# A change to a kernel

A Trainium2 kernel in raw Bass. Each change is traced through the code before it is run; then its result is given, and at the end why.

## The inputs

From the reference program:

~~~python
kernel_name = 'mk_conv_preact_d2_conv_nhwc512_r2_6c1608'
~~~

The reference program's inputs, by name, type and shape:

~~~text
x: float32 [8, 32, 32, 256]
L0_conv_qkv_w: float32 [768, 256]
L0_conv_qkv_b: float32 [768]
L0_conv_bias_table: float32 [225, 16]
L1_conv_W: float32 [256, 256]
L1_conv_b: float32 [256]
~~~

## The kernel

This version passes the check below. Parts that the changes do not touch are left out, as marked.

~~~python
# ... lines 1 to 13 stand in the diff
    D = C // HEADS
    HALVES = C // 128
    WROWS = HEIGHT // WIN
    WCOLS = WIDTH // WIN
    ROWS = SAMPLES * WROWS
    PAIRS = ROWS * 2
    ROWTOK = WCOLS * WS
    QUADS = 4
    QK_SCALE = float(D) ** -0.5
    TAU = 2.0
    EPS = 1e-5
    GROUP = C // 32
    MASK = -100.0
# ... lines 27 to 35 stand in the diff
            return ctx.enter_context(nc.sbuf_tensor(name, shape, dt))
        def sem(name):
            return ctx.enter_context(nc.semaphore(name))
        xc = sb("xc", [128, ROWS, HALVES * ROWTOK], f32)
# ... lines 40 to 48 stand in the diff
        group_avg = sb("group_avg", [128, 128], f32)
# ... lines 50 to 58 left out
        rstd = sb("rstd", [128, (SAMPLES + 1) * HALVES], f32)
# ... lines 60 to 73 stand in the diff
        q_flat = sb("q_flat", [128, 2, HALVES * ROWTOK], f16)
        k_flat = sb("k_flat", [128, 2, HALVES * ROWTOK], f16)
        q_hi = [sb(f"q_hi{i}", [128, HALVES, WCOLS, QUADS, WS], f16) for i in range(2)]
        q_lo = [sb(f"q_lo{i}", [128, QUADS, HALVES * ROWTOK], f16) for i in range(2)]
        k_hi = [sb(f"k_hi{i}", [128, HALVES, WCOLS, 2, WS], f16) for i in range(2)]
# ... lines 79 to 86 left out
        max_rows = [sb(f"max_rows{i}", [128, 128], bf16) for i in range(2)]
# ... lines 88 to 99 stand in the diff
        banks = [t[:, j, :] for t in (max_ps, score_ps, pv_ps, proj_ps) for j in range(2)]
# ... lines 101 to 119 stand in the diff
        norm_dve = sem("norm_dve")
# ... lines 121 to 123 left out
        xn_lo_done = sem("xn_lo_done")
        q_ps_done = sem("q_ps_done")
        k_ps_done = sem("k_ps_done")
# ... lines 127 to 143 left out
        score_ps_done = sem("score_ps_done")
        p_hi_done = sem("p_hi_done")
        p_lo_done = sem("p_lo_done")
# ... lines 147 to 164 stand in the diff
        def one(tensor, row):
            return tensor[:, bass.ds(row, 1), :].rearrange("p a n -> p (a n)")
# ... lines 167 to 175 left out
        def times_slots(n, k, per):
            return (n + (4 - k % 4)) * (per // 4)
        def has_sample(s, ahead):
            return not isinstance(s, int) or s + ahead < SAMPLES
        def is_first(n, lag):
            return isinstance(n, int) and n < lag
        def is_last_body(s):
            return isinstance(s, int) and s == SAMPLES - 1
        def is_last_row(row, ahead=1):
            return isinstance(row, int) and row + ahead >= ROWS
        def is_last_y(y):
            return isinstance(y, int) and y == WROWS - 1
        def over_y(eng, body):
            body(0)
# ... lines 190 to 206 stand in the diff
        free_averages = proj_ps[:, 0, 0:2 * NORMS]
        spare_averages = pv_ps[:, 0, 512 - 2 * NORMS:512]
# ... lines 209 to 280 stand in the diff
            pool.memset(flip[:, :], 0.0)
# ... lines 282 to 287 left out
            pool.affine_select(out=turned, in_=turned, compare_op=ALU.not_equal, fill=1.0, base=1 - WS,
                               pattern=[[0, 2], [1, WS]], channel_multiplier=1).then_inc(const_step, 1)
# ... lines 290 to 314 left out
            def low_part(slot, done):
                pool.wait_ge(xn_hi_done, done)
                pool.tensor_tensor(xn_lo[slot][:, :], xn[slot][:, :], xn_hi[slot][:, :].bitcast(f32), ALU.subtract)\
                    .then_inc(xn_lo_done, 1)
# ... lines 319 to 323 left out
            pool.wait_ge(setup_dve, 3)
# ... lines 325 to 379 stand in the diff
                for h in range(HALVES):
                    col = bass.ds(sample * HALVES + h, 1)
                    last = act.activation(xn[slot][:, h * ROWTOK:(h + 1) * ROWTOK],
                                          one(xc, row)[:, h * ROWTOK:(h + 1) * ROWTOK], ACT.Identity,
                                          bias=shift[:, col], scale=rstd[:, col])
                last.then_inc(xn_done, 1)
            def xn_high(slot, done):
                act.wait_ge(xn_done, done)
                act.activation(xn_hi[slot][:, :], xn[slot][:, :], ACT.Copy).then_inc(xn_hi_done, 1)
# ... lines 389 to 394 left out
            def q_high(done):
                act.wait_ge(q_ps_done, done)
                wait(act, q_hi_done, done - 1)
                with_bias(q_flat, 0).then_inc(q_flat_done, 1)
            def k_high(done):
                act.wait_ge(k_ps_done, done)
                wait(act, k_hi_done, done - 1)
                with_bias(k_flat, HALVES).then_inc(k_flat_done, 1)
            def v_high(slot, done):
                act.wait_ge(v_ps_done, done)
                for p in range(2):
                    for w in range(2):
                        for e in range(2):
# ... lines 408 to 424 stand in the diff
            act.wait_ge(const_step, 8)
# ... lines 426 to 451 stand in the diff
                if not is_last_row(row):
# ... lines 453 to 465 left out
                wait(act, pv_ps_done, n - 1)
                for w in range(2):
                    wait(act, p_lo_done, n * 2 + (w - 1))
# ... lines 469 to 490 stand in the diff
                    wait(act, h_ps_done, m - 1)
                    xn_high(t % 2, m + (ROWS + 1))
# ... lines 493 to 500 stand in the diff
        @block.vector
        def _(dve):
            dve.memset(b_raw, 0.0).then_inc(setup_dve, 1)
            dve.memset(ones_r[:, :].bitcast(f32), 1.0)
            dve.memset(masks[:, :, :], 0.0).then_inc(setup_dve, 1)
# ... lines 506 to 509 left out
            dve.wait_ge(setup_dve, 2)
            dve.memset(masks[:, 1, :].rearrange("p (y x) -> p y x", x=WIN)[:, :, WIN // 2:WIN], 1.0)
            dve.memset(masks[:, 2, WS // 2:WS], 1.0).then_inc(mask_step, 1)
# ... lines 513 to 518 left out
            dve.tensor_scalar(parity_mask[:, 0:1], flags[:, 2:3], -1.0, 1.0, ALU.mult, ALU.add).then_inc(mask_step, 1)
# ... lines 520 to 522 left out
            dve.tensor_copy(ident_b[:, :], ident[:, :]).then_inc(mask_step, 1)
# ... lines 524 to 529 left out
            dve.wait_ge(b_loaded, 48)
# ... lines 531 to 533 left out
            last.then_inc(setup_dve, 1)
            def row_stats(stats, at, row):
                for h in range(HALVES):
                    last = dve.bn_stats(stats[:, bass.ds(at, 1), h, :].rearrange("p a n -> p (a n)"),
                                        one(xc, row)[:, h * ROWTOK:(h + 1) * ROWTOK])
# ... lines 539 to 545 stand in the diff
                instruction.then_inc(norm_dve, 1)
                dve.wait_ge(norm_dve, norm * NORM_STEPS + number)
            def norm_moments(norm, stats, samples):
# ... lines 549 to 562 left out
            def norm_roots(norm, first, width):
# ... lines 564 to 574 left out
                dve.tensor_tensor(shift[:, cols], neg_mean[:, cols], rstd[:, cols], ALU.mult).then_inc(norm_ready, 1)
# ... lines 576 to 578 left out
            norm_means(0, 0, HALVES, free_averages)
# ... lines 580 to 594 stand in the diff
                                       pv_ps[half, :, :].rearrange("p b (n h) -> p h (b n)", h=HEADS)[:, e:HEADS:2, :])
            last.then_inc(setup_dve, 1)
            def low_with_bias(flat, first):
                for h in range(HALVES):
                    tok = slice(h * ROWTOK, (h + 1) * ROWTOK)
# ... lines 600 to 602 left out
            def q_split(slot, done, spread=0):
                dve.wait_ge(q_flat_done, done)
                wait(dve, q_spread[1 - slot], spread)
# ... lines 606 to 632 left out
            def maxima(n, p):
# ... lines 634 to 639 left out
                dve.tensor_tensor(max_split[p][:, 16:32], neg_max[:, :], max_split[p][:, 0:16], ALU.subtract)\
                    .then_inc(max_split_done, 1)
            def attention_out(m, k, beside=None):
# ... lines 643 to 649 stand in the diff
                for w in range(2):
                    rows = slice(w * WS, (w + 1) * WS)
# ... lines 652 to 654 left out
                last.then_inc(attn_done, 1)
            dve.wait_ge(const_step, 8)
            q_split(0, 1)
# ... lines 658 to 667 stand in the diff
            def pair(n, row, k, s):
# ... lines 669 to 678 stand in the diff
                if not is_last_row(row):
# ... lines 680 to 690 left out
                if is_last_body(s) and k == 4:
                    dve.wait_ge(x1_stats_done, ROWS - WROWS)
# ... lines 693 to 711 left out
                    norm_spreads(SAMPLES, EARLY)
# ... lines 713 to 724 stand in the diff
            norm_moments(last, x1_stats[:, ROWS - WROWS:ROWS], 1)
            norm_means(last, EARLY, HALVES, free_averages)
            norm_spreads(last, HALVES)
# ... lines 728 to 748 stand in the diff
                    if is_first(y, 1) and t == 1:
                        norm_roots(last, EARLY, HALVES)
            over_y(dve, lif_units)
# ... lines 752 to 766 stand in the diff
            def average_variances(norm, width, averages):
# ... lines 768 to 823 stand in the diff
            def max_scores(m, row, k):
# ... lines 825 to 827 left out
                wait(pe, max_rows_done, m)
                for w in range(2):
                    pe.matmul(max_ps[:, w, :], ident_r[:, :], bias_q[:, variant(k, w), :], start=True, stop=False)
                    wx = 2 * (k % 2) + w
# ... lines 832 to 839 left out
            def scores(n, row, k):
# ... lines 841 to 859 left out
                for w in range(2):
# ... lines 861 to 863 left out
                    last.then_inc(score_ps_done, 1)
# ... lines 865 to 868 left out
            def weigh_values(m, row, k, beside=None):
# ... lines 870 to 872 left out
                wait(pe, attn_done, m)
                if beside:
                    beside()
                for h in range(HALVES):
                    cols = pv_ps[:, h, 0:2 * WIN_N].rearrange("p (w g n) -> p w g n", w=2, g=QUADS)
                    for g in range(QUADS):
                        for at, (pp, vv) in enumerate(((p_hi, v_hi), (p_hi, v_lo), (p_lo, v_hi))):
                            last = pe.matmul(cols[:, :, g, :], pp[p][:, h * QUADS + g, :, :].rearrange("p w i -> p (w i)"),
# ... lines 881 to 913 stand in the diff
                nxt = (k // 2 + 1) % 2
# ... lines 915 to 921 stand in the diff
                    pe.wait_ge(setup_act, SETUP_ACT)
                    pe.wait_ge(setup_dve, SETUP_DVE)
# ... lines 924 to 936 left out
                if not (isinstance(n, int) and n + 1 >= PAIRS):
# ... lines 938 to 991 stand in the diff
~~~

## The check

Each version is built for the chip and then run in the instruction-level simulator with its race detector on. The run must end, and the outputs must be finite and agree with the reference within bounds. A version can fail by a data race, a semaphore race, a deadlock, NaN or inf, wrong values, a read of memory that it has not written, or a refusal by the build. The simulator fills memory that was never written with NaN and refuses most reads of bytes that still belong to an earlier tile.

## Change 1, to the kernel above

~~~diff
--- before.py
+++ after.py
@@ -1,13 +1,13 @@
 import concourse.bass as bass
 from concourse import mybir
 from contextlib import ExitStack
-def swin_attention_then_lif_kernel(nc, x, qkv_w, qkv_b, bias_table, lif_w, lif_b, out):
+def swin_attention_then_lif_kernel(nc, image, x, qkv_w, qkv_b, bias_table, lif_w, lif_b, out):
     f32, f32r = mybir.dt.float32, mybir.dt.float32r
     f16, bf16, i32 = mybir.dt.float16, mybir.dt.bfloat16, mybir.dt.int32
     ALU = mybir.AluOpType
     ACT = mybir.ActivationFunctionType
     AX = mybir.AxisListType
-    SAMPLES, HEIGHT, WIDTH, C = x.shape
+    SAMPLES, HEIGHT, WIDTH, C = image
     WIN = 8
     WS = WIN * WIN
     HEADS = bias_table.shape[1]
@@ -27,9 +27,6 @@
     OUTS = 3 * C + C
     PV_N = 2 * (D + 1)
     WIN_N = QUADS * PV_N
-    x_windows = x.rearrange("s (y yi) (wx xi) c -> (s y) wx yi xi c", yi=WIN, xi=WIN)
-    x_rows = x.rearrange("s (y a yi) w c -> (s y) (yi w) a c", a=2, yi=WIN // 2)
-    out_rows = out.rearrange("s (y a yi) w c -> (s y) (yi w) a c", a=2, yi=WIN // 2)
     ctx = ExitStack()
     with ctx:
         def sb(name, shape, dt):
@@ -40,9 +37,8 @@
         w_hi = sb("w_hi", [128, HALVES, OUTS], f32r)
         w_lo = sb("w_lo", [128, HALVES, OUTS], f32r)
         b_row = sb("b_row", [128, C], f32r)
-        b_cols = sb("b_cols", [128, 2 * HALVES], f32)
-        ones_r = sb("ones_r", [128, 128], f32r)
-        vbias = sb("vbias", [128, C], f32)
+        b_cols = sb("b_cols", [128, 3 * HALVES], f32)
+        ones_r = sb("ones_r", [128, ROWTOK], f32r)
         ident = sb("ident", [128, 128], f32)
         ident_r = sb("ident_r", [128, 128], f32r)
         ident_b = sb("ident_b", [128, 128], bf16)
@@ -60,14 +56,13 @@
         shift = sb("shift", [128, (SAMPLES + 1) * HALVES], f32)
         tiny = [sb(f"tiny{i}", [128, SAMPLES * HALVES], f32) for i in range(6)]
         root_guess = sb("root_guess", [128, SAMPLES * HALVES], i32)
-        wstage = sb("wstage", [128, OUTS // 128, C], f32)
-        bias_sum = wstage[:, :, :].rearrange("p t c -> p (t c)").rearrange("p (v n) -> p v n", v=4)
+        w_raw = sb("w_raw", [128, HALVES, OUTS], f32)
+        bias_sum = w_raw[:, :, :].rearrange("p h n -> p (h n)").rearrange("p (v n) -> p v n", v=4)
         bias_raw = sb("bias_raw", [WS, WS * HEADS], f32)
         flip = sb("flip", [WS, 128], f32)
         masks = sb("masks", [128, 4, WS], f32)
         bits = sb("bits", [128, 4], i32)
         flags = sb("flags", [128, 3], f32)
-        xstage = sb("xstage", [128, 4, 2 * C], f32)
         xn = [sb(f"xn{i}", [128, HALVES * ROWTOK], f32) for i in range(2)]
         xn_hi = [sb(f"xn_hi{i}", [128, HALVES * ROWTOK], f32r) for i in range(2)]
         xn_lo = [sb(f"xn_lo{i}", [128, HALVES * ROWTOK], f32r) for i in range(2)]
@@ -88,12 +83,9 @@
         b_raw = probs[:, :, :, :].rearrange("p g w i -> p (g w i)")[:, 0:C]
         recip = sb("recip", [128, HALVES, 2, 2 * QUADS], f32)
         attn = [sb(f"attn{i}", [128, HALVES, 2 * QUADS, D], f32) for i in range(2)]
-        x1 = [sb(f"x1_{i}", [128, C], f32) for i in range(2)]
-        lif_x = [q[:, :, :].bitcast(f32).rearrange("p g n -> p (g n)")[:, i * 512:(i + 1) * 512]
-                 for q in q_lo for i in range(2)]
-        charged = [q[:, :, :, :, :].bitcast(f32).rearrange("p h w g i -> p (h w g i)")[:, 0:2 * C]
-                   for q in q_hi]
-        membrane = k_hi[0][:, :, :, :, :].bitcast(f32).rearrange("p h w e j -> p (h w e j)")
+        attn_cm = [sb(f"attn_cm{i}", [128, HALVES, 128], f32) for i in range(2)]
+        charged = [sb(f"charged{i}", [128, HALVES * ROWTOK], f32) for i in range(2)]
+        membrane = sb("membrane", [128, HALVES * ROWTOK], f32)
         max_ps, score_ps, pv_ps, proj_ps = [
             ctx.enter_context(nc.psum_tensor(name, [128, 2, 512], f32))
             for name in ("max_ps", "score_ps", "pv_ps", "proj_ps")]
@@ -101,19 +93,14 @@
         w_loaded = sem("w_loaded")
         tab_loaded = sem("tab_loaded")
         b_loaded = sem("b_loaded")
-        vb_loaded = sem("vb_loaded")
         const_step = sem("const_step")
         setup_pe = sem("setup_pe")
         setup_act = sem("setup_act")
         setup_dve = sem("setup_dve")
         masked = sem("masked")
         mask_step = sem("mask_step")
-        in_loaded = [sem(f"in_loaded{i}") for i in range(4)]
-        in_turned = [sem(f"in_turned{i}") for i in range(4)]
-        in_kept = [sem(f"in_kept{i}") for i in range(4)]
-        tile_loaded = [sem(f"tile_loaded{i}") for i in range(4)]
-        tile_turned = sem("tile_turned")
-        tile_kept = sem("tile_kept")
+        first_loaded = [sem(f"first_loaded{i}") for i in range(4)]
+        x_loaded = sem("x_loaded")
         x_stats_done = sem("x_stats_done")
         x1_stats_done = sem("x1_stats_done")
         norm_pe = sem("norm_pe")
@@ -147,18 +134,14 @@
         pv_ps_done = sem("pv_ps_done")
         recip_done = sem("recip_done")
         attn_done = sem("attn_done")
-        res_loaded = [sem(f"res_loaded{i}") for i in range(4)]
-        res_done = sem("res_done")
+        attn_turned = sem("attn_turned")
+        attn_kept = sem("attn_kept")
         x1_done = sem("x1_done")
-        x1_turned = sem("x1_turned")
-        x1_kept = sem("x1_kept")
-        lif_loaded = [sem(f"lif_loaded{i}") for i in range(4)]
         h_ps_done = sem("h_ps_done")
-        lif_xt_done = sem("lif_xt_done")
         charge_done = sem("charge_done")
         reset_done = sem("reset_done")
         spike_done = sem("spike_done")
-        stored = [sem(f"stored{i}") for i in range(4)]
+        stored = sem("stored")
         def wait(eng, s, value):
             if not isinstance(value, int) or value > 0:
                 eng.wait_ge(s, value)
@@ -190,17 +173,14 @@
             with eng.Fori(1, WROWS - 1) as y:
                 body(y)
             body(WROWS - 1)
-        AHEAD = 3
         BODY = 2 * WROWS
-        TILES = (SAMPLES - 2) * BODY
-        W_TILES = OUTS // 128
-        W_SCALES = [QK_SCALE, 1.0, 1.0, 1.0 / TAU]
+        W_SCALES = ((0, C, QK_SCALE), (C, 3 * C, 1.0), (3 * C, OUTS, 1.0 / TAU))
         NORMS = SAMPLES * HALVES
         EARLY = NORMS - HALVES
         NEWTONS = 3
         NORM_STEPS = 6 + 3 * NEWTONS
-        SETUP_DVE = 9
-        SETUP_ACT = 17
+        SETUP_DVE = 6
+        SETUP_ACT = 12
         def v_part(p, w, e):
             return proj_ps[w * WS:(w + 1) * WS, 0, p * C:(p + 1) * C]\
                 .rearrange("p (h g e d) -> p h g e d", h=HALVES, g=QUADS, e=2)[:, :, :, e, :]
@@ -209,72 +189,39 @@
         block = ctx.enter_context(nc.Block())
         @block.sync
         def _(sp):
-            def load_sample(s):
-                for slot in range(4):
-                    wait(sp, in_turned[slot], s)
-                    sp.dma_start(xstage[:, slot, :].rearrange("p (a c) -> p a c", a=2),
-                                 x_rows[s * WROWS + slot:s * WROWS + slot + 1].rearrange("r p a c -> p (r a) c"))\
-                      .then_inc(in_loaded[slot], 16)
-            load_sample(0)
-            sp.dma_start(wstage[:, 0:3 * C // 128, :], qkv_w.rearrange("(t p) c -> p t c", p=128)).then_inc(w_loaded, 16)
-            sp.dma_start(wstage[:, 3 * C // 128:W_TILES, :], lif_w.rearrange("(t p) c -> p t c", p=128)).then_inc(w_loaded, 16)
+            for y in range(WROWS):
+                sp.dma_start(xc[:, y, :], x[0, :, y, :]).then_inc(first_loaded[y], 16)
+            sp.dma_start(w_raw[:, :, 0:3 * C], qkv_w.rearrange("(h p) n -> p h n", p=128)).then_inc(w_loaded, 16)
+            sp.dma_start(w_raw[:, :, 3 * C:OUTS], lif_w.rearrange("(h p) n -> p h n", p=128)).then_inc(w_loaded, 16)
             span = 2 * WIN - 1
             for yj in range(WIN):
                 src = bass.AP(tensor=bias_table.tensor, offset=yj * span * HEADS,
                               ap=[[HEADS, WIN], [span * HEADS, WIN], [1, WIN * HEADS]])
                 sp.dma_start(bias_raw[yj * WIN:(yj + 1) * WIN, :], src).then_inc(tab_loaded, 16)
-            load_sample(1)
-            def load_residual(row, p, slot):
-                for w in range(2):
-                    sp.dma_start(xstage[w * WS:(w + 1) * WS, slot, 0:C],
-                                 x_windows[bass.ds(row, 1), 2 * p + w]).then_inc(res_loaded[slot], 16)
-            def load_tile(row, a, slot):
-                sp.dma_start(xstage[:, slot, C:2 * C], x_rows[bass.ds(row, 1), :, a, :].rearrange("r p c -> (r p) c"))\
-                  .then_inc(tile_loaded[slot], 16)
+            for y in range(WROWS):
+                sp.dma_start(xc[:, WROWS + y, :], x[1, :, y, :]).then_inc(x_loaded, 16)
             def spread_q(slot, done):
                 sp.wait_ge(q_lo_done, done)
                 for g in range(QUADS):
                     rows = slice(32 * g, 32 * g + 32)
                     sp.dma_start(q_lo[slot][rows, g, :], q_flat[rows, 1, :]).then_inc(q_spread[slot], 16)
-            for slot in range(4):
-                sp.wait_ge(in_turned[slot], 2)
-                load_residual(slot // 2, slot % 2, slot)
             sp.wait_ge(const_step, 10)
             spread_q(0, 1)
             def pair(n, row, k, s):
-                if has_sample(s, 2) and k + 3 < BODY:
-                    wait(sp, tile_turned, n)
-                    for t in range(4) if k == 0 else [k + 3]:
-                        load_tile(row - k // 2 + (2 * WROWS + t // 2), t % 2, t % 4)
+                if k % 2 == 0 and has_sample(s, 2):
+                    sp.wait_ge(x_loaded, row * 16 + WROWS * 16)
+                    sp.dma_start(one(xc, row + 2 * WROWS), x[bass.ds(s + 2, 1), :, k // 2, :].rearrange("s p n -> (s p) n"))\
+                      .then_inc(x_loaded, 16)
                 if k % 2 == 0 and not is_last_row(row):
                     spread_q((k // 2 + 1) % 2, row + 2)
-                if not is_first(n, 1) and not (isinstance(n, int) and n + 3 >= PAIRS):
-                    sp.wait_ge(x1_done, n)
-                    load_residual(row + (1 + k % 2), (k + 3) % 2, (k + 3) % 4)
             run(sp, pair)
-            sp.wait_ge(score_ps_done, 2 * PAIRS)
-            def store(y, t):
-                slot = t % 4
-                sp.wait_ge(spike_done, y * SAMPLES + (t + 1))
-                sp.dma_start(out_rows[bass.ds(y + t * WROWS, 1)].rearrange("r p a c -> p (r a) c"),
-                             xstage[:, slot, :].rearrange("p (a c) -> p a c", a=2)).then_inc(stored[slot], 16)
-            def load(y, t):
-                wait(sp, lif_xt_done, y * SAMPLES + (t - 3))
-                sp.dma_start(lif_x[t % 4], one(xc, y + t * WROWS)).then_inc(lif_loaded[t % 4], 16)
-            def lif_units(y):
+            def store_units(y):
                 for t in range(SAMPLES):
-                    if t + AHEAD < SAMPLES:
-                        load(y, t + AHEAD)
-                    elif not is_last_y(y):
-                        load(y + 1, t + AHEAD - SAMPLES)
-                    store(y, t)
-            sp.wait_ge(x1_kept, 2 * AHEAD * WROWS)
-            for t in range(AHEAD):
-                load(0, t)
-            sp.wait_ge(x1_kept, PAIRS)
-            over_y(sp, lif_units)
-            for slot in range(4):
-                sp.wait_ge(stored[slot], 16 * SAMPLES * WROWS // 4)
+                    sp.wait_ge(spike_done, y * SAMPLES + (t + 1))
+                    sp.dma_start(out[t, :, bass.ds(y, 1), :].rearrange("p y n -> p (y n)"), one(xc, y + t * WROWS))\
+                      .then_inc(stored, 16)
+            over_y(sp, store_units)
+            sp.wait_ge(stored, 16 * ROWS)
         @block.gpsimd
         def _(pool):
             pool.memset(ident[:, :], 0.0).then_inc(const_step, 1)
@@ -325,55 +272,40 @@
             ones_of_values(v_hi[2:4]).then_inc(const_step, 1)
             pool.wait_ge(const_step, 10)
             pool.wait_ge(mask_step, 5)
-            pool.wait_ge(setup_dve, 8)
+            pool.wait_ge(setup_dve, 5)
             for v in range(1, 4):
                 pool.tensor_tensor(bias_sum[:, v, :].rearrange("p (g i) -> p g i", i=WS),
                                    bias_sum[:, 0, :].rearrange("p (g i) -> p g i", i=WS),
                                    masks[:, v:v + 1, :].to_broadcast([128, 2 * QUADS, WS]), ALU.add).then_inc(masked, 1)
             low_part(1, 2)
-            pool.wait_ge(vb_loaded, 16)
-            def add_residual(m, k):
-                pool.wait_ge(attn_done, m + 1)
-                pool.wait_ge(res_done, m + 1)
-                wait(pool, x1_turned, m - 1)
-                pool.tensor_tensor(x1[k % 2][:, :], attn[k % 2][:, :, :, :].rearrange("p h n d -> p (h n d)"),
-                                   xstage[:, k, 0:C], ALU.add).then_inc(x1_done, 1)
+            def add_attention(m, row, p):
+                pool.wait_ge(attn_kept, m + 1)
+                tokens = one(xc, row).rearrange("p (h n) -> p h n", h=HALVES)[:, :, p * 128:(p + 1) * 128]
+                pool.tensor_tensor(tokens, tokens, attn_cm[p][:, :, :], ALU.add).then_inc(x1_done, 1)
             def pair(n, row, k, s):
                 p = k % 2
                 if p == 1 and not is_last_row(row, 2):
                     low_part(k // 2 % 2, row + 3)
-                pool.wait_ge(res_loaded[k % 4], times_slots(n, k, 32))
-                pool.tensor_tensor(xstage[:, k % 4, 0:C], xstage[:, k % 4, 0:C], vbias[:, :], ALU.add).then_inc(res_done, 1)
                 wait(pool, pv_ps_done, n - 1)
                 for w in range(2):
                     pool.wait_ge(p_hi_done, n * 2 + (w + 1))
                     pool.tensor_tensor(p_lo[p][:, :, w, :], probs[:, :, w, :], p_hi[p][:, :, w, :], ALU.subtract)\
                         .then_inc(p_lo_done, 1)
-                if not is_first(n, 1):
-                    add_residual(n - 1, (k - 1) % 4)
+                if not is_first(n, 2):
+                    add_attention(n - 2, row - 1, p)
             run(pool, pair)
-            add_residual(PAIRS - 1, 3)
+            for p in range(2):
+                add_attention(PAIRS - 2 + p, ROWS - 1, p)
             def lif_units(y):
                 for t in range(SAMPLES):
                     low_part(t % 2, y * SAMPLES + (ROWS + t + 1))
             over_y(pool, lif_units)
         @block.scalar
         def _(act):
-            act.dma_start(vbias[:, :], qkv_b[2 * C:3 * C].partition_broadcast(128)).then_inc(vb_loaded, 16)
-            act.dma_start(b_cols[:, :], qkv_b[0:2 * C].rearrange("(t p) -> p t", p=128),
-                          allow_slow_non_contiguous=True).then_inc(b_loaded, 16)
+            act.dma_start(b_cols[:, :], qkv_b).then_inc(b_loaded, 16)
             act.wait_ge(setup_dve, 1)
             for r in (0, 32):
                 act.dma_start(b_raw[r:r + 1, :], lif_b.rearrange("(o c) -> o c", o=1)).then_inc(b_loaded, 16)
-            def keep_sample(s):
-                for slot in range(4):
-                    act.wait_ge(in_turned[slot], s + 1)
-                    for h in range(HALVES):
-                        src = banks[slot][:, h * ROWTOK:(h + 1) * ROWTOK].rearrange("p (y w x) -> p w y x", y=WIN, w=WCOLS)
-                        dst = xc[:, s * WROWS + slot, h * ROWTOK:(h + 1) * ROWTOK]\
-                            .rearrange("p (w y x) -> p w y x", y=WIN, w=WCOLS)
-                        last = act.activation(dst, src, ACT.Copy)
-                    last.then_inc(in_kept[slot], 1)
             def normalise(row, sample, slot, norm, done):
                 act.wait_ge(norm_ready, norm)
                 wait(act, xn_lo_done, done - 1)
@@ -408,17 +340,12 @@
                             last = act.activation(v_hi[2 * slot + p][e * WS:(e + 1) * WS, :, w, :, e, 0:D],
                                                   v_part(p, w, e), ACT.Copy)
                 last.then_inc(v_hi_done, 1)
-            keep_sample(0)
-            for b in range(4):
-                act.wait_ge(setup_pe, b + 1)
-                for j in range(2):
-                    kind = (b % 2) * 2 + j
-                    act.activation(w_hi[:, b // 2, kind * C:(kind + 1) * C], banks[b][:, j * C:(j + 1) * C], ACT.Copy,
-                                   scale=W_SCALES[kind]).then_inc(setup_act, 1)
+            act.wait_ge(w_loaded, 32)
+            for first, end, scale in W_SCALES:
+                act.activation(w_hi[:, :, first:end], w_raw[:, :, first:end], ACT.Copy, scale=scale).then_inc(setup_act, 1)
             normalise(0, 0, 0, 1, 0)
             xn_high(0, 1)
             normalise(1, 0, 1, 1, 1)
-            keep_sample(1)
             act.wait_ge(setup_dve, 3)
             q_high(1)
             k_high(1)
@@ -426,26 +353,19 @@
             v_high(0, 1)
             xn_high(1, 2)
             for v in range(4):
-                act.wait_ge(setup_pe, 6 + v)
+                act.wait_ge(setup_pe, 2 + v)
                 act.activation(bias_q[:, v, :], banks[4 + v % 2], ACT.Copy).then_inc(setup_act, 1)
             act.activation(b_row[:, :], b_raw, ACT.Copy).then_inc(setup_act, 1)
             for v in range(4):
                 act.activation(bias_hi[:, v, :], bias_sum[:, v, :], ACT.Copy).then_inc(setup_act, 1)
             act.wait_ge(const_step, 10)
-            def keep_tile(n, row, a):
+            def keep_attention(m, p):
+                wait(act, x1_done, m - 1)
+                act.wait_ge(attn_turned, m + 1)
                 for h in range(HALVES):
-                    src = proj_ps[:, 1, C + h * 128:C + (h + 1) * 128].rearrange("p (y w x) -> p w y x", w=WCOLS, x=WIN)
-                    dst = one(xc, row)[:, h * ROWTOK:(h + 1) * ROWTOK]\
-                        .rearrange("p (w y x) -> p w y x", y=WIN, w=WCOLS)[:, :, a * WIN // 2:(a + 1) * WIN // 2, :]
-                    last = act.activation(dst, src, ACT.Copy)
-                last.then_inc(tile_kept, 1)
-            def keep_x1(m, row, k):
-                for h in range(HALVES):
-                    src = proj_ps[:, 1, h * 128:(h + 1) * 128].rearrange("p (w y x) -> p w y x", w=2, y=WIN)
-                    dst = one(xc, row)[:, h * ROWTOK:(h + 1) * ROWTOK]\
-                        .rearrange("p (y w x) -> p w y x", y=WIN, w=WCOLS)[:, 2 * (k % 2):2 * (k % 2) + 2]
-                    last = act.activation(dst, src, ACT.Copy)
-                last.then_inc(x1_kept, 1)
+                    last = act.activation(attn_cm[p][:, h, :], proj_ps[:, 1, h * 128:(h + 1) * 128], ACT.Identity,
+                                          bias=b_cols[:, 2 * HALVES + h:2 * HALVES + h + 1])
+                last.then_inc(attn_kept, 1)
             def pair(n, row, k, s):
                 p = k % 2
                 nxt = (k // 2 + 1) % 2
@@ -469,22 +389,14 @@
                     act.wait_ge(score_ps_done, n * 2 + (w + 1))
                     scores = score_ps[:, w, :].rearrange("p (g i) -> p g i", i=WS)
                     act.activation(probs[:, :, w, :], scores, ACT.Exp)
-                    if w == 1:
-                        if not is_first(n, 2):
-                            act.wait_ge(x1_turned, n - 1)
-                        if has_sample(s, 2):
-                            act.wait_ge(tile_turned, n + 1)
                     act.activation(p_hi[p][:, :, w, :], scores, ACT.Exp).then_inc(p_hi_done, 1)
                 if not is_first(n, 2):
-                    keep_x1(n - 2, row - 1, k)
-                if has_sample(s, 2):
-                    keep_tile(n, row + 2 * WROWS, p)
+                    keep_attention(n - 2, p)
             run(act, pair)
             def unit_normed(y, t):
                 normalise(y + t * WROWS, t, t % 2, SAMPLES + (2 if t == SAMPLES - 1 else 1), y * SAMPLES + (ROWS + t))
             unit_normed(0, 0)
-            act.wait_ge(x1_turned, PAIRS - 1)
-            keep_x1(PAIRS - 2, ROWS - 1, 0)
+            keep_attention(PAIRS - 2, 0)
             def lif_units(y):
                 for t in range(SAMPLES):
                     m = y * SAMPLES + t
@@ -493,8 +405,7 @@
                     if t + 1 < SAMPLES:
                         unit_normed(y, t + 1)
                         if is_first(y, 1) and t == 0:
-                            act.wait_ge(x1_turned, PAIRS)
-                            keep_x1(PAIRS - 1, ROWS - 1, 1)
+                            keep_attention(PAIRS - 1, 1)
                     elif not is_last_y(y):
                         unit_normed(y + 1, 0)
             over_y(act, lif_units)
@@ -539,7 +450,10 @@
                 return last
             def sample_stats(s):
                 for slot in range(4):
-                    dve.wait_ge(in_kept[slot], s + 1)
+                    if s == 0:
+                        dve.wait_ge(first_loaded[slot], 16)
+                    else:
+                        dve.wait_ge(x_loaded, 16 * WROWS)
                     last = row_stats(x_stats, slot, s * WROWS + slot)
                 last.then_inc(x_stats_done, 1)
             def step(instruction, norm, number):
@@ -580,15 +494,13 @@
             norm_spreads(0, HALVES)
             norm_variances(0, HALVES, free_averages)
             norm_roots(0, 0, HALVES)
-            for b in range(4):
-                dve.wait_ge(setup_act, 2 * b + 2)
-                for j in range(2):
-                    kind = (b % 2) * 2 + j
-                    cols = slice(kind * C, (kind + 1) * C)
-                    last = dve.scalar_tensor_tensor(w_lo[:, b // 2, cols], banks[b][:, j * C:(j + 1) * C], W_SCALES[kind],
-                                                    w_hi[:, b // 2, cols].bitcast(f32), ALU.mult, ALU.subtract)
-                last.then_inc(setup_dve, 1)
-            dve.wait_ge(setup_pe, 5)
+            for n, (first, end, scale) in enumerate(W_SCALES):
+                dve.wait_ge(setup_act, n + 1)
+                last = dve.scalar_tensor_tensor(w_lo[:, :, first:end], w_raw[:, :, first:end], scale,
+                                                w_hi[:, :, first:end].bitcast(f32), ALU.mult, ALU.subtract)
+            last.then_inc(setup_dve, 1)
+            dve.wait_ge(setup_dve, 4)
+            dve.wait_ge(setup_pe, 1)
             for e in range(2):
                 half = slice(e * WS, (e + 1) * WS)
                 last = dve.tensor_copy(bias_sum[half, 0, :].rearrange("p (g i) -> p g i", i=WS),
@@ -643,7 +555,7 @@
                 dve.wait_ge(pv_ps_done, m + 1)
                 if beside:
                     beside()
-                wait(dve, x1_done, m - 1)
+                wait(dve, attn_turned, m - 1)
                 heads = pv_ps[:, :, 0:2 * WIN_N].rearrange("p h (w n d) -> p h w n d", w=2, d=D + 1)
                 dve.reciprocal(recip[:, :, :, :], heads[:, :, :, :, D]).then_inc(recip_done, 1)
                 dve.wait_ge(recip_done, m + 1)
@@ -658,10 +570,10 @@
             k_split(0, 1)
             v_low(0, 1)
             maxima(0, 0)
-            dve.wait_ge(setup_act, 13)
+            dve.wait_ge(setup_act, 8)
             dve.tensor_tensor(b_row[32:33, :], b_raw[32:33, :], b_row[32:33, :].bitcast(f32), ALU.subtract)
             for v in range(4):
-                dve.wait_ge(setup_act, 14 + v)
+                dve.wait_ge(setup_act, 9 + v)
                 last = dve.tensor_tensor(bias_lo[:, v, :], bias_sum[:, v, :], bias_hi[:, v, :].bitcast(f32), ALU.subtract)
             last.then_inc(setup_dve, 1)
             dve.wait_ge(const_step, 10)
@@ -669,10 +581,10 @@
                 p = k % 2
                 nxt = (k // 2 + 1) % 2
                 if k > 0 and p == 0 and has_sample(s, 2):
-                    dve.wait_ge(tile_kept, n)
+                    dve.wait_ge(x_loaded, row * 16 + WROWS * 16)
                     row_stats(x_stats, k // 2 - 1, row + (2 * WROWS - 1))
-                elif k == 0 and not (isinstance(s, int) and s == 0) and has_sample(s, 1):
-                    dve.wait_ge(tile_kept, n)
+                elif k == 0 and not is_first(n, 1) and has_sample(s, 1):
+                    dve.wait_ge(x_loaded, row * 16 + WROWS * 16)
                     row_stats(x_stats, WROWS - 1, row + (2 * WROWS - 1)).then_inc(x_stats_done, 1)
                 if k == 0 and has_sample(s, 1) and not is_first(n, 1):
                     dve.wait_ge(x_stats_done, s + 2)
@@ -713,12 +625,12 @@
                 if is_last_body(s) and k == 6:
                     norm_roots(SAMPLES, 0, EARLY)
                 if p == 0 and not is_first(n, 4):
-                    dve.wait_ge(x1_kept, n - 2)
+                    dve.wait_ge(x1_done, n - 2)
                     row_stats(x1_stats, row - 2, row - 2).then_inc(x1_stats_done, 1)
             run(dve, pair)
             attention_out(PAIRS - 1, 3)
             for back in (2, 1):
-                dve.wait_ge(x1_kept, PAIRS + 2 - 2 * back)
+                dve.wait_ge(x1_done, PAIRS + 2 - 2 * back)
                 row_stats(x1_stats, ROWS - back, ROWS - back).then_inc(x1_stats_done, 1)
             dve.wait_ge(x1_stats_done, ROWS)
             last = SAMPLES + 1
@@ -728,21 +640,20 @@
             def lif_units(y):
                 for t in range(SAMPLES):
                     m = y * SAMPLES + t
-                    h_ps = banks[t % 4]
+                    h_ps = banks[t]
                     dve.wait_ge(h_ps_done, m + 1)
                     wait(dve, spike_done, y * SAMPLES + (t - 1))
                     if t == 0:
-                        dve.tensor_copy(charged[t % 2], h_ps).then_inc(charge_done, 1)
+                        dve.tensor_copy(charged[t % 2][:, :], h_ps).then_inc(charge_done, 1)
                     else:
                         dve.wait_ge(reset_done, m)
-                        dve.scalar_tensor_tensor(charged[t % 2], membrane, 1.0 - 1.0 / TAU, h_ps, ALU.mult, ALU.add)\
+                        dve.scalar_tensor_tensor(charged[t % 2][:, :], membrane[:, :], 1.0 - 1.0 / TAU, h_ps, ALU.mult, ALU.add)\
                            .then_inc(charge_done, 1)
                     dve.wait_ge(charge_done, m + 1)
-                    dve.scalar_tensor_tensor(membrane, charged[t % 2], 1.0, charged[t % 2], ALU.is_lt, ALU.mult)\
+                    dve.scalar_tensor_tensor(membrane[:, :], charged[t % 2][:, :], 1.0, charged[t % 2][:, :], ALU.is_lt, ALU.mult)\
                        .then_inc(reset_done, 1)
-                    dve.wait_ge(lif_xt_done, m + 1)
-                    wait(dve, stored[t % 4], y * 32 + (t // 4) * 16)
-                    dve.scalar_tensor_tensor(xstage[:, t % 4, :], charged[t % 2], 1.0, banks[4 + t % 4], ALU.is_ge, ALU.add)\
+                    dve.scalar_tensor_tensor(one(xc, y + t * WROWS), charged[t % 2][:, :], 1.0, one(xc, y + t * WROWS),
+                                             ALU.is_ge, ALU.add)\
                        .then_inc(spike_done, 1)
                     if is_first(y, 1) and t == 0:
                         norm_variances(last, HALVES, free_averages)
@@ -752,15 +663,6 @@
         @block.tensor
         def _(pe):
             pe.wait_ge(const_step, 4)
-            def turn_sample(s):
-                for slot in range(4):
-                    pe.wait_ge(in_loaded[slot], (s + 1) * 16)
-                    wait(pe, setup_dve, 3 * s + s * (slot + 1))
-                    for h in range(HALVES):
-                        for a in range(2):
-                            last = pe.transpose(banks[slot][:, h * ROWTOK + a * 128:h * ROWTOK + (a + 1) * 128],
-                                                xstage[:, slot, a * C + h * 128:a * C + (h + 1) * 128], ident[:, :])
-                    last.then_inc(in_turned[slot], 1)
             def average_means(norm, width, averages):
                 pe.wait_ge(norm_dve, norm * NORM_STEPS + 1)
                 pe.matmul(averages[:, 0:width], group_avg[:, :], moments[:, 0:width, 0], start=True, stop=True).then_inc(norm_pe, 1)
@@ -768,56 +670,44 @@
                 pe.wait_ge(norm_dve, norm * NORM_STEPS + 4)
                 pe.matmul(averages[:, NORMS:NORMS + width], group_avg[:, :], tiny[2][:, 0:width], start=True, stop=True)\
                   .then_inc(norm_pe, 1)
-            turn_sample(0)
             pe.wait_ge(const_step, 6)
             average_means(0, HALVES, free_averages)
-            pe.wait_ge(w_loaded, 32)
-            for b in range(4):
-                pe.wait_ge(in_kept[b], 1)
-                for j in range(4):
-                    tile = (b % 2) * 4 + j
-                    last = pe.transpose(banks[b][:, j * 128:(j + 1) * 128],
-                                        wstage[:, tile, (b // 2) * 128:(b // 2 + 1) * 128], ident[:, :])
-                last.then_inc(setup_pe, 1)
-                if b == 0:
-                    average_variances(0, HALVES, free_averages)
+            average_variances(0, HALVES, free_averages)
             pe.wait_ge(tab_loaded, 16 * WIN)
             for j in range(2):
                 last = pe.matmul(pv_ps[:, j, :], flip[:, :], bias_raw[:, j * 512:(j + 1) * 512], start=True, stop=True)
             last.then_inc(setup_pe, 1)
-            turn_sample(1)
-            def project_channels(bank, first, slot):
+            def project_channels(bank, first, slot, bias=False):
                 for h in range(HALVES):
-                    dst = proj_ps[:, bank, h * ROWTOK:(h + 1) * ROWTOK]
+                    dst = bank[:, h * ROWTOK:(h + 1) * ROWTOK]
                     cols = slice(first + h * 128, first + (h + 1) * 128)
+                    if bias:
+                        pe.matmul(dst, b_row[:, h * 128:(h + 1) * 128], ones_r[:, :], start=True, stop=False)
                     for c in range(HALVES):
                         tok = slice(c * ROWTOK, (c + 1) * ROWTOK)
-                        pe.matmul(dst, w_hi[:, c, cols], xn_hi[slot][:, tok], start=(c == 0), stop=False)
+                        pe.matmul(dst, w_hi[:, c, cols], xn_hi[slot][:, tok], start=(c == 0 and not bias), stop=False)
                         pe.matmul(dst, w_hi[:, c, cols], xn_lo[slot][:, tok], start=False, stop=False)
                         last = pe.matmul(dst, w_lo[:, c, cols], xn_hi[slot][:, tok], start=False, stop=(c == HALVES - 1))
                 return last
-            def project_tokens(dst, tile, first, slot, bias):
+            def project_tokens(dst, tile, first, slot):
                 cols = slice(first, first + C)
-                if bias:
-                    pe.matmul(dst, ones_r[:, :], b_row[:, :], start=True, stop=False)
                 for c in range(HALVES):
                     tok = slice(c * ROWTOK + tile * 128, c * ROWTOK + (tile + 1) * 128)
-                    pe.matmul(dst, xn_hi[slot][:, tok], w_hi[:, c, cols], start=(c == 0 and not bias), stop=False)
+                    pe.matmul(dst, xn_hi[slot][:, tok], w_hi[:, c, cols], start=(c == 0), stop=False)
                     pe.matmul(dst, xn_hi[slot][:, tok], w_lo[:, c, cols], start=False, stop=False)
                     last = pe.matmul(dst, xn_lo[slot][:, tok], w_hi[:, c, cols], start=False, stop=(c == HALVES - 1))
                 return last
             def project_q(slot, r):
                 pe.wait_ge(xn_lo_done, r + 1)
                 wait(pe, v_lo_done, r)
-                project_channels(0, 0, slot).then_inc(q_ps_done, 1)
-            def project_k(slot, r, tiles=0):
-                wait(pe, x1_kept, 2 * r - 4)
-                wait(pe, tile_kept, tiles)
-                project_channels(1, C, slot).then_inc(k_ps_done, 1)
+                project_channels(banks[6], 0, slot).then_inc(q_ps_done, 1)
+            def project_k(slot, r):
+                wait(pe, attn_kept, 2 * r - 4)
+                project_channels(banks[7], C, slot).then_inc(k_ps_done, 1)
             def project_v(slot, r):
                 pe.wait_ge(q_lo_done, r + 1)
                 for p in range(2):
-                    last = project_tokens(proj_ps[:, 0, p * C:(p + 1) * C], p, 2 * C, slot, False)
+                    last = project_tokens(proj_ps[:, 0, p * C:(p + 1) * C], p, 2 * C, slot)
                 last.then_inc(v_ps_done, 1)
             def variant(k, w):
                 return 2 * (k // 2 == WROWS - 1) + (2 * (k % 2) + w == WCOLS - 1)
@@ -881,33 +771,27 @@
                                              vv[k][:, h, :, g, :, :].rearrange("p w e d -> p w (e d)"),
                                              start=(at == 0), stop=(at == 2))
                 last.then_inc(pv_ps_done, 1)
-            def turn_x1(m, k):
-                pe.wait_ge(x1_done, m + 1)
-                wait(pe, x1_kept, m)
+            def turn_attention(m, p):
+                pe.wait_ge(attn_done, m + 1)
+                wait(pe, attn_kept, m)
+                tokens = attn[p][:, :, :, :].rearrange("p h n d -> p (h n d)")
                 for h in range(HALVES):
-                    last = pe.transpose(proj_ps[:, 1, h * 128:(h + 1) * 128], x1[k % 2][:, h * 128:(h + 1) * 128],
-                                        ident[:, :])
-                last.then_inc(x1_turned, 1)
-            def turn_tile(n, k):
-                pe.wait_ge(tile_loaded[k % 4], times_slots(n, k, 16))
-                for h in range(HALVES):
-                    last = pe.transpose(proj_ps[:, 1, C + h * 128:C + (h + 1) * 128],
-                                        xstage[:, k % 4, C + h * 128:C + (h + 1) * 128], ident[:, :])
-                last.then_inc(tile_turned, 1)
+                    last = pe.transpose(proj_ps[:, 1, h * 128:(h + 1) * 128], tokens[:, h * 128:(h + 1) * 128], ident[:, :])
+                last.then_inc(attn_turned, 1)
+            pe.wait_ge(setup_dve, 4)
             project_q(0, 0)
             project_k(0, 0)
             project_v(0, 0)
-            pe.wait_ge(setup_dve, 8)
+            pe.wait_ge(setup_dve, 5)
             for v in range(4):
                 wait(pe, masked, v)
-                wait(pe, setup_act, 8 + max(v - 1, 0))
+                if v >= 2:
+                    pe.wait_ge(setup_act, 2 + v)
                 for j in range(4):
                     last = pe.transpose(banks[4 + v % 2][:, j * 128:(j + 1) * 128], bias_sum[:, v, j * 128:(j + 1) * 128],
                                         ident[:, :])
                 last.then_inc(setup_pe, 1)
-            for slot in range(4):
-                pe.wait_ge(in_kept[slot], 2)
-            pe.wait_ge(setup_act, 12)
+            pe.wait_ge(setup_act, 7)
             max_scores(0, 0, 0)
             def pair(n, row, k, s):
                 p = k % 2
@@ -915,7 +799,7 @@
                 if not is_last_row(row):
                     if p == 0:
                         project_q(nxt, row + 1)
-                        project_k(nxt, row + 1, n if has_sample(s, 2) else TILES)
+                        project_k(nxt, row + 1)
                     else:
                         project_v(nxt, row + 1)
                 if is_first(n, 1):
@@ -938,54 +822,53 @@
                     max_scores(n + 1, row + 1 if p else row, (k + 1) % BODY)
                 if p == 0 and not is_last_row(row):
                     pe.wait_ge(k_ps_read, row + 2)
-                if has_sample(s, 2):
-                    wait(pe, tile_kept, n)
                 if not is_first(n, 2):
-                    turn_x1(n - 2, k)
-                if has_sample(s, 2):
-                    turn_tile(n, k)
+                    turn_attention(n - 2, p)
             run(pe, pair)
             weigh_values(PAIRS - 1, ROWS - 1, 3)
-            turn_x1(PAIRS - 2, 0)
-            pe.wait_ge(attn_done, PAIRS)
+            turn_attention(PAIRS - 2, 0)
             def lif_units(y):
                 for t in range(SAMPLES):
                     m = y * SAMPLES + t
-                    s = t % 4
-                    pe.wait_ge(lif_loaded[s], y * 32 + (t // 4 + 1) * 16)
-                    wait(pe, spike_done, y * SAMPLES + (t - 3))
-                    for h in range(HALVES):
-                        for a in range(2):
-                            last = pe.transpose(banks[4 + s][:, a * C + h * 128:a * C + (h + 1) * 128],
-                                                lif_x[s][:, h * ROWTOK + a * 128:h * ROWTOK + (a + 1) * 128], ident[:, :])
-                    last.then_inc(lif_xt_done, 1)
                     if is_first(y, 1) and t == 0:
-                        turn_x1(PAIRS - 1, 1)
+                        turn_attention(PAIRS - 1, 1)
+                    wait(pe, spike_done, m - 7)
+                    if is_first(y, 1) and t == 6:
+                        pe.wait_ge(norm_dve, (SAMPLES + 1) * NORM_STEPS + 5)
+                        pe.wait_ge(attn_kept, PAIRS)
+                    pe.wait_ge(xn_lo_done, m + (ROWS + 1))
+                    project_channels(banks[t], 3 * C, t % 2, True).then_inc(h_ps_done, 1)
+                    if is_first(y, 1) and t == 0:
+                        average_means(SAMPLES + 1, HALVES, free_averages)
                     if is_first(y, 1) and t == 1:
                         average_variances(SAMPLES + 1, HALVES, free_averages)
-                        pe.wait_ge(norm_dve, (SAMPLES + 1) * NORM_STEPS + 5)
-                        pe.wait_ge(x1_kept, PAIRS)
-                    pe.wait_ge(xn_lo_done, y * SAMPLES + (ROWS + t + 1))
-                    for a in range(2):
-                        last = project_tokens(banks[s][:, a * C:(a + 1) * C], a, 3 * C, t % 2, True)
-                    last.then_inc(h_ps_done, 1)
-                    if is_first(y, 1) and t == 0:
-                        average_means(SAMPLES + 1, HALVES, free_averages)
             over_y(pe, lif_units)
-_INS = ['x', 'L0_conv_qkv_w', 'L0_conv_qkv_b', 'L0_conv_bias_table', 'L1_conv_W', 'L1_conv_b']
 def kernel(**inputs):
     import numpy as _np
     import concourse.bacc as _bacc
     from concourse import mybir as _mybir
     from concourse.bass_utils import run_bass_kernel_spmd as _run
+    x = inputs["x"]
+    samples, height, width, channels = x.shape
+    rows, cols, halves = height // 8, width // 8, channels // 128
+    tiled = _np.asarray(x).reshape(samples, rows, 8, cols, 8, halves, 128).transpose(0, 6, 1, 5, 3, 2, 4)
+    laid_out = {
+        "x": tiled.reshape(samples, 128, rows, halves * cols * 64),
+        "qkv_w": _np.asarray(inputs["L0_conv_qkv_w"]).T,
+        "qkv_b": _np.asarray(inputs["L0_conv_qkv_b"]).reshape(-1, 128).T,
+        "bias_table": inputs["L0_conv_bias_table"],
+        "lif_w": _np.asarray(inputs["L1_conv_W"]).T,
+        "lif_b": inputs["L1_conv_b"],
+    }
     nc = _bacc.Bacc("TRN2", target_bir_lowering=False, num_devices=1)
     arrays, args = {}, []
-    for name in _INS:
-        a = _np.ascontiguousarray(inputs[name])
+    for name, array in laid_out.items():
+        a = _np.ascontiguousarray(array)
         arrays[f"in_{name}_dram"] = a
         args.append(nc.dram_tensor(f"in_{name}_dram", a.shape, _mybir.dt.from_np(a.dtype), kind="ExternalInput").ap())
     shape = arrays["in_x_dram"].shape
     args.append(nc.dram_tensor("out_0_dram", shape, _mybir.dt.float32, kind="ExternalOutput").ap())
-    swin_attention_then_lif_kernel(nc, *args)
+    swin_attention_then_lif_kernel(nc, x.shape, *args)
     r = _run(nc, [arrays], core_ids=[0])
-    return r.results[0]["out_0_dram"]
+    out = r.results[0]["out_0_dram"].reshape(samples, 128, rows, halves, cols, 8, 8)
+    return out.transpose(0, 2, 5, 4, 6, 3, 1).reshape(samples, height, width, channels)
~~~

### Trace

1. The hunks in order.
- Header, constants: `image` supplies the shape; the three rearranged DRAM views go.
- Buffers: `b_cols` grows to 6 columns, `ones_r` to [128, ROWTOK]; `vbias`, `xstage`, `x1` go; `w_raw` replaces `wstage` under `bias_sum`; `attn_cm`, `charged`, `membrane` are real buffers.
- Semaphores: `first_loaded`, `x_loaded`, `attn_turned`, `attn_kept`, single `stored`; SETUP_DVE 6, SETUP_ACT 12.
- sync: x lands directly in `xc`; stores leave from `xc`.
- gpsimd: `add_attention` adds in place into `xc`.
- scalar: `w_hi` from `w_raw`; `keep_attention` with the v bias.
- vector: `w_lo` from SBUF, new waits, spike in place in `xc`.
- tensor: input, weight and x1 turns go; `turn_attention`; LIF projected by channel into `banks[t]`.
- Host: layouts in and out.

2. Shapes. The old `y * 32 + (t // 4) * 16` implies 8 samples. Two 512-wide `bias_raw` pieces give HEADS 16; WCOLS 4, HALVES 2, C 256, D 16, ROWTOK 256, ROWS 32, PAIRS 64. `banks[t]` for t 0 to 7 uses exactly eight banks. Space: about 11 KiB per partition goes and 8.5 KiB comes, so the total shrinks.

3. Host layout. `transpose(0, 6, 1, 5, 3, 2, 4)` yields sample, channel, window row, half, window column, yi, xi. That matches the old `"p (w y x)"` destination in `xc`. The output permutation (0, 2, 5, 4, 6, 3, 1) inverts it. The weights go in as `.T`, so `(h p) n -> p h n` puts input channels on partitions. `qkv_b` reshaped and turned gives column t for channels 128t, so columns 4 and 5 are v.

4. Setup counts. `setup_act`: three weight copies, bias_q 4 to 7, b_row 8, bias_hi 9 to 12; the waits 8, `9 + v`, 7 and 12 fit. `setup_dve`: 1, 2, 3 as before, w_lo 4, bias_sum 5, bias_lo 6. `setup_pe`: flip 1, variants 2 to 5; ACT waits `2 + v`. PE reuse of bank 4 at v=2 needs bias_q 0 read, which is 4 = `2 + v`.

5. Is `w_raw` overwritten through `bias_sum` too early? ACT's reads end at setup_act 3, which DVE waited for; DVE's own reads end at `dve.wait_ge(setup_dve, 4)`, ahead of the copy. Pool waits setup_dve 5. PE no longer reads that buffer. Ordered.

6. Setup cycle? ACT's weight copies need `w_loaded` and, ahead of it, setup_dve 1, which DVE's first memset gives. DVE reaches norm_roots(0) using PE averages, then setup_act 3, then setup_pe 1, which PE gives after `tab_loaded`. PE then waits setup_dve 4 and xn_lo_done 1. No engine waits on a later line of another here. Bank 6 averages are read before norm_ready, hence before project_q.

7. `x_loaded`. Sample 1 gives 64 in total. At row 0 the queue waits 64, loads row 8, reaching 80; at row 1 it waits 80. So the four initial loads are complete before another starts, then one is in flight at a time, and partial increments cannot satisfy a wait. DVE at row 1 (k=2) waits 80 and reads row 8. At s=6, k=0, row 24 it waits 24*16+64 = 448, and 28 DMAs give 448; it reads row 31. The last body has no wait.

8. Attention chain, n=10, m=8. PE waits attn_done 9 and attn_kept 8, and writes bank 7. ACT waits x1_done 7 (the add of pair 6, same `attn_cm[0]`) and attn_turned 9. Pool waits attn_kept 9 and writes row 4, where row is 5. DVE may rewrite `attn[0]` for pair 10 only at attn_turned 9. Each reuse is covered.

9. Does project_k overwrite an unread turn in bank 7? At n=10 it projects r=6 and waits attn_kept 8, covering turn 7, the last one issued. The turn in pair 10 follows `k_ps_read` row + 2.

10. Does the in-place Pool add race with ACT's normalise of that row? ACT normalised it earlier in its strict FIFO, and Pool waits for a later ACT increment. DVE stats preceded norm_ready. The residual is the raw x in `xc`; `p * 128` selects windows 2p and 2p+1 in both halves, matching the transposed token order.

11. The v bias is added after division by the softmax sum, where the weights sum to one. Columns 4 and 5 arrive before b_loaded 48, then setup_dve 3, which ACT awaits. The lines between are unshown, but the increment follows the wait.

12. x1 stats: n=10, row 5 waits x1_done 8 and reads row 3, pairs 6 and 7. Pair 7's add is in Pool pair 9. At the end the waits are 62 and 64 for rows 30 and 31.

13. Tail cycle? Pool performs add 63 before its first LIF low part, needing attn_kept 64. ACT reaches keep 63 after unit_normed(0,0), keep 62, xn_high 33 and unit_normed(0,1), which needs xn_lo_done 32, already reached in the pairs. Keep 63 needs attn_turned 64; PE issues turn 63 first in t=0, before waiting xn_lo_done 33, and needs only attn_kept 63. So the chain advances: keep 63, add 63, low part 33, projection, then average_means once DVE has x1_done 64. At t=1 average_variances needs norm_dve step 4, before DVE's LIF loop. unit_normed(0,7) waits norm_ready 10, given after DVE t=1. The tail drains.

14. LIF banks. Banks 1, 4 and 5 were last read by DVE before attn_done 64, awaited in turn 63; bank 0 was last read by ACT before max_rows_done 64, which PE awaits in its last `scores`. Banks 2 and 3 were read by ACT before attn_kept 63. Bank 6 at t=6 waits norm_dve step 5; bank 7 has attn_kept 64. At y=1, t=0, m=8 waits spike_done 1, which covers bank 0's read. These are the bank-level guards the Trainium skill's PSUM page asks for.

15. LIF bias: rows 0 and 32 of `b_row`, others zero, against all-ones `ones_r` sum hi plus lo per output channel. One start per half; the page says `first_mm` clears bits, not data, so half 0, already complete, survives half 1's start.

16. Spike writes `xc` row y + 4t after that row's normalise, ordered through xn_lo_done and h_ps_done. The store waits spike_done m + 1, and stored ends at 16*32 = 512. Each row is normalised once, so nothing reads it afterward.

17. The riskiest new access is the in-place `xc` row, shared by DMA, ACT, DVE and Pool; `pool.wait_ge(attn_kept, m + 1)` and the x1_done waits close it. No fault appears in the printed lines, so the forecast is a pass, with a remainder for unshown lines.

Verdict before the run: it passes the check (chance of passing: 88 in 100).

### Result

The version passed the check.

## Why change 1 passed

A near version failed with a data race:

~~~text
RaceCondition: Single-core race (core 0)
READ(w_lo) without proper synchronization with prior op WRITE(w_lo) which is DVE instruction #51, but this READ is only synchronized with DVE instructions through #50.
Prior Instruction I-2398 : DVE TensorScalarPtr wait:S[setup_act]>=1 out=[dt.float32r@w_lo_set:[[2048, 128], [1024, 2], [1, 256]]] in=[dt.float32@w_raw_set:[[2048, 128], [1024, 2], [1, 256]], 0.25, dt.float32@w_hi_set:[[2048, 128], [1024, 2], [1, 256]]] op0=AluOpType.mult reverse0=False op1=AluOpType.subtract reverse1=False apply_transpose=False is_tensor_scalar_addr=False is_scalar_tensor_tensor=True is_tensor_tensor_scan=False negate_second_output=False 
[cut]
~~~

From that version to this one:

~~~diff
--- before.py
+++ after.py
@@ -779,4 +779,5 @@
                     last = pe.transpose(proj_ps[:, 1, h * 128:(h + 1) * 128], tokens[:, h * 128:(h + 1) * 128], ident[:, :])
                 last.then_inc(attn_turned, 1)
+            pe.wait_ge(setup_dve, 4)
             project_q(0, 0)
             project_k(0, 0)
~~~

The place most easily broken was the first read of `w_lo` by TensorE. Change 1 drops the old weight transposes and writes `w_lo` on VectorE with three `scalar_tensor_tensor` calls, of which only the last carries `then_inc(setup_dve, 1)`, making the count 4. `project_q(0, 0)` multiplies with `w_lo[:, c, cols]`, and its own wait, `xn_lo_done`, says nothing about that write; `v_lo_done` is waited for only for later rows.

The line that orders it is `pe.wait_ge(setup_dve, 4)` just ahead of `project_q(0, 0)`. The near version lacks exactly this line. Its message names a read of `w_lo` against DVE instruction #51, the multiply by 0.25 over columns 0 to 255 (the q part, `QK_SCALE`), with the reader synchronised only through #50. PE's own `norm_pe`/`norm_dve` exchange ended earlier, so it did not cover that write. The later `pe.wait_ge(setup_dve, 5)` stands after all three projections.

The rule comes from the message and the Trainium skill: engines run in parallel and are ordered only through semaphores. The increment on the third instruction covers the first two as well, since VectorE's queue is strict FIFO; the passing run accepts that in the simulator.

On a chip. No chip run of this version is shown, and a pass in the simulator leaves that open.

The trace in hindsight. No run contradicts the forecast, but the deciding line was barely traced. Step 6 says "PE then waits setup_dve 4" only while looking for a cycle, and step 4 lists "w_lo 4"; no step asks who orders PE's first read of `w_lo`. Step 17 names the `xc` add as riskiest, while the near run points to `w_lo`.

Three smaller sentences are too wide. Step 5's "PE no longer reads that buffer" holds for the weights only, since PE still transposes `bias_sum`, which is the same memory. Step 13's "needs only attn_kept 63" leaves out `attn_done` 64, which step 14 names. Step 16's "Each row is normalised once" holds for the LIF phase only, since the attention phase normalises each row too.

Step 11 rested on left-out lines and said so; step 9 also leans on left-out lines, for the increments of `k_ps_read`. The pass settles those doubts for the simulator only.

To carry over. When a change rewrites a producer and removes the old consumer-side waits, find for each consumer's first read the wait that reaches the producer's increment, and check that it stands before that read.
